# A change to a kernel

A Trainium2 kernel in raw Bass. Each change is traced through the code before it is run; then its result is given, and at the end why.

## The inputs

The reference program's inputs, by name, type and shape:

~~~text
x: float32 [8, 1024, 512]
condB_zX: float32 [8]
condB_zY: float32 [8]
condB_zR: float32 [8]
itok_B_0_2: int32 [8]
itok_B_0_7: int32 [8]
itok_B_0_6: int32 [8]
L1_cond_W1: float32 [512, 128]
L1_cond_b1: float32 [128]
L1_cond_v: float32 [128]
L2_cond_weight: float32 [8, 512, 512]
L2_cond_bias: float32 [8, 512]
L3_cond_down_w: float32 [8, 512, 128]
L3_cond_down_b: float32 [8, 128]
L3_cond_up_w: float32 [8, 128, 512]
L3_cond_up_b: float32 [8, 512]
L3_cond_ln_g: float32 [8, 512]
L3_cond_ln_b: float32 [8, 512]
~~~

## The kernel

This version passes the check below. Parts that the changes do not touch are left out, as marked.

~~~python
from contextlib import ExitStack
import numpy as np
import concourse.bass as bass
from concourse import mybir
F32 = mybir.dt.float32
F32R = mybir.dt.float32r
I32 = mybir.dt.int32
ALU = mybir.AluOpType
ACT = mybir.ActivationFunctionType
AX = mybir.AxisListType
P = 128
BIG = -1.0e30
EPS = 1e-5
TABLE = 7
Z_X, Z_Y, CENTRE, MINUS_R, IS_PREFIX, IS_POSTFIX, IS_CLOZE = range(7)
def wait_past(eng, sem, count):
    if isinstance(count, int) and count <= 0:
        return
    eng.wait_ge(sem, count)
class Chain:
    def __init__(self, sem, per_batch):
        self.sem, self.per_batch, self.n = sem, per_batch, 0
    def start(self):
        assert self.n in (0, self.per_batch)
# ... lines 25 to 30 left out
def build(nc, x, condB_zX, condB_zY, condB_zR, itok_B_0_2, itok_B_0_7, itok_B_0_6,
          L1_W1, L1_b1, L1_v, L2_w, L2_b, L3_dw, L3_db, L3_uw, L3_ub, L3_g, L3_b, out):
    B, S, D = x.shape
    A = L1_W1.shape[1]
    NJ = S // P
    KD = D // P
    NC = NJ // 2
    NSUB, NPROF = L2_w.shape[0], L3_dw.shape[0]
# ... lines 39 to 42 left out
    YB, XB, OB = 3, 2, 4
    with ExitStack() as ctx:
        def sb(name, shape, dt=F32):
            return ctx.enter_context(nc.sbuf_tensor(name, shape, dt))
        def ps(name, cols):
            return ctx.enter_context(nc.psum_tensor(name, [P, cols], F32))
        def sem(name):
            return ctx.enter_context(nc.semaphore(name))
        ident = sb("ident", [P, P])
        masks = sb("masks", [P, 3, MASK])
        rows_on = sb("rows_on", [P, 2, P], F32R)
# ... lines 54 to 62 left out
        xn = sb("xn", [P, NC, 2, D + 2])
        xu = sb("xu", [P, NC, 2, D])
        xd = sb("xd", [P, 2, 2, D])
# ... lines 66 to 74 left out
        x2f = sb("x2f", [P, 2, S])
        x1, x1t, x2h, x2l = [], [], [], []
        for q in range(2):
            with nc.sbuf_tensor(f"x1t{q}", [P, KD, S], F32) as a:
                x1t.append(a)
            x2l.append(sb(f"x2l{q}", [P, KD, S], F32R))
            with nc.sbuf_tensor(f"x1{q}", [P, KD, NJ, P], F32) as a:
                x1.append(a)
            x2h.append(sb(f"x2h{q}", [P, KD, S], F32R))
        wn = sb("wn", [P, KD, D])
        wth = sb("wth", [P, KD, D], F32R)
        wtl = sb("wtl", [P, KD, D], F32R)
# ... lines 87 to 89 left out
        wu = sb("wu", [P, D])
        wuh = sb("wuh", [P, 2, D], F32R)
        wul = sb("wul", [P, 2, D], F32R)
        b_col = sb("b_col", [P, KD])
        bd_col = sb("bd_col", [P, 1])
        bz = sb("bz", [P, 1])
        rows = sb("rows", [P, D])
# ... lines 97 to 102 stand in the diff
        x3 = sb("x3", [P, XB, D])
        o_sb = sb("o_sb", [P, OB, D])
        strip = o_sb[:, 0, 0:P + 2]
        beside = o_sb[:, 0, 2 * P:3 * P]
        ends = o_sb[0:2 * NJ, 1:3, :].rearrange("p i (j m) -> p (i j) m", m=P)
        edges = o_sb[0:2 * NJ, 3, :]
        own0 = x2f[:, :, :].rearrange("p i (j d) -> p i j d", j=2)
        stats = sb("stats", [P, OB, 6])
        mv = sb("mv", [P, OB, 2])
        norm = sb("norm", [P, 2 * OB + 2])
        ve, rstd = norm[:, 0:OB], norm[:, OB:2 * OB]
        minus_half, carrier = norm[:, 2 * OB:2 * OB + 1], norm[:, 2 * OB + 1:2 * OB + 2]
        ys = [ps(f"y{i}", D) for i in range(YB)]
        NF = 5
        front_ps = ctx.enter_context(nc.psum_tensor("front_ps", [P, NF, 512], F32))
        pair_a = front_ps[:, 0:2, :].rearrange("p b n -> p (b n)")
        pair_b = front_ps[:, 2:4, :].rearrange("p b n -> p (b n)")
        cbank = front_ps[:, 4, :]
# ... lines 121 to 127 stand in the diff
        GROUP_BANK = ((0, 1, 2), (3, 4, 2))
        GROUP_ORDER = (2, 0, 1)
        NG = len(GROUPS)
# ... lines 131 to 160 left out
        around = sem("around")
        own_done = sem("own_done")
        l0_done = sem("l0_done")
        xt_ps = sem("xt_ps")
        x1t_ready = sem("x1t_ready")
# ... lines 166 to 180 left out
        alb_ready = sem("alb_ready")
        pt_ready = sem("pt_ready")
        p_mm = sem("p_mm")
# ... lines 184 to 189 stand in the diff
        vl_ready = sem("vl_ready")
        bz_ps = sem("bz_ps")
        bz_ready = sem("bz_ready")
        wt_ps = sem("wt_ps")
        wth_ready = sem("wth_ready")
        wtl_ready = sem("wtl_ready")
# ... lines 196 to 200 left out
        z_ps = sem("z_ps")
        zf_ready = sem("zf_ready")
        zl_ready = sem("zl_ready")
# ... lines 204 to 209 stand in the diff
        y_free = sem("y_free")
        last_sum = sem("last_sum")
        last_stored = [sem(f"last_stored{i}") for i in range(OB)]
        mv_ready = sem("mv_ready")
        ve_ready = sem("ve_ready")
        rstd_ready = sem("rstd_ready")
        scaled = sem("scaled")
# ... lines 217 to 221 left out
        x_loaded = [sem(f"x_loaded{c}") for c in range(NC)]
        below_added = [sem(f"below_added{c}") for c in range(NC)]
        base_stored = [sem(f"base_stored{i}") for i in range(XB)]
        stored = [sem(f"stored{i}") for i in range(OB)]
        CREDIT = NJ
        LAST, FIRST_LAST = B - 1, 2
        SEEDED = (1, 3, 4, 5, 6, 7)
        CONST_DMAS, SCALAR_DMAS, CONST_MADE = 3, 4, 3
        X_DMAS = [5] + [2] * (NC - 1)
        BELOW_DMAS = [1] * (NC - 1) + [4]
# ... lines 232 to 246 left out
        def _(sp):
# ... lines 248 to 251 left out
            def load_scalars():
                for q, z in enumerate((condB_zX, condB_zY, condB_zR)):
                    sp.dma_start(raw3[:, q, :], spread(z)).then_inc(scalars_in, 16)
                sp.dma_start(tok_i[:, :], spread(itok_B_0_2)).then_inc(scalars_in, 16)
            def load_first(c):
                r0 = c * 2 * P
                sp.dma_start(xn[:, c, :, 1:D + 1], x[0:1, r0:r0 + 2 * P, :].rearrange(
# ... lines 259 to 268 left out
            def load_x(n, c):
                r0, size = c * 2 * P, 2 * P
                wait_past(sp, l0_done, NC * (n - 1) + c + 1)
# ... lines 272 to 285 left out
                get(xn[:, c, :, 1:D + 1], r0, r0 + size)
# ... lines 287 to 289 left out
            def load_rows(n):
                subject = token(itok_B_0_7, n, NSUB)
# ... lines 292 to 298 stand in the diff
                sp.dma_start(wu[:, :], L3_uw[bass.ds(profile, 1), :, :].rearrange("s p h -> p (s h)")
                             ).then_inc(up_loaded, 16)
            def load_linear(n):
                subject = token(itok_B_0_7, n, NSUB)
                profile = token(itok_B_0_6, n, NPROF)
                wait_past(sp, wt_ps, 3 * n)
                wait_past(sp, bz_ps, n)
                sp.dma_start(wn[:, :, :], L2_w[bass.ds(subject, 1), :, :].rearrange(
                    "s (k p) h -> p (s k) h", p=P)).then_inc(wt_loaded, 16)
                sp.dma_start(wd[:, :, :], L3_dw[bass.ds(profile, 1), :, :].rearrange(
                    "s (k p) h -> p (s k) h", p=P)).then_inc(wt_loaded, 16)
                sp.dma_start(b_col[:, :], L2_b[bass.ds(subject, 1), :].rearrange(
                    "s (k p) -> p (s k)", p=P), allow_slow_non_contiguous=True).then_inc(wt_loaded, 16)
                wait_past(sp, bz_ready, n)
                sp.dma_start(bd_col[:, :], L3_db[bass.ds(profile, 1), :].rearrange("s p -> p s")
                             ).then_inc(wt_loaded, 16)
            def load_scale(n, q):
                profile = token(itok_B_0_6, n, NPROF)
                wait_past(sp, y_free, NJ * (n - 1) + CREDIT)
                sp.dma_start(g_row[:, q, :], L3_g[bass.ds(profile, 1), :].to_broadcast([P, D])
                             ).then_inc(g_loaded, 16)
            def load(n, q):
# ... lines 321 to 323 left out
                for c in range(NC):
# ... lines 325 to 336 left out
            for c in range(NC):
# ... lines 338 to 345 left out
        def _(pool):
# ... lines 347 to 382 left out
            def add_below(m, c):
                r0, size = c * 2 * P, 2 * P
                pool.wait_ge(x_loaded[c], 16 * X_DMAS[c] * m + 16)
                def add(dst, lo, hi):
# ... lines 387 to 391 left out
                    pool.dma_start(dst, src, accum_op=ALU.add).then_inc(below_added[c], 16)
                if c == NC - 1:
                    add(xu[:, c, 0, :], r0 + 1, r0 + 1 + P)
                    add(xu[0:112, c, 1, :], r0 + P + 1, r0 + P + 113)
                    add(xu[112:P - 1, c, 1, :], r0 + P + 113, S)
                    add(xu[P - 1:P, c, 1, :], S - 2, S - 1)
                else:
                    add(xu[:, c, :, :], r0 + 1, r0 + 1 + size)
            def left_and_right(m, c):
                pool.wait_ge(halo, NC * m + c + 1)
                wait_past(pool, l0_done, NC * m + c - 1)
                pool.tensor_tensor(xd[:, c % 2, :, :], xn[:, c, :, 0:D], xn[:, c, :, 2:D + 2],
                                   ALU.add).then_inc(pool_a, 1)
            def first_left_and_right(c):
                pool.wait_ge(halo, c + 1)
                wait_past(pool, scaled_rows, c - 1)
                pool.tensor_tensor(xd[:, c % 2, :, :], xn[:, c, :, 0:D], xn[:, c, :, 2:D + 2],
                                   ALU.add).then_inc(pool_a, 1)
            def bias_rest(n, q):
                pool.wait_ge(wul_ready, n + 1)
                pool.wait_ge(bias_h, n + 1)
                rest = bias[P // 2:P, q, :]
                pool.tensor_tensor(rest, rows[P // 2:P, :], rest.bitcast(F32),
                                   ALU.subtract).then_inc(bias_ready, 1)
                pool.wait_ge(bias_ready, n + 1)
            def root(b, t):
                r = t % OB
# ... lines 419 to 424 stand in the diff
                pool.dma_start(out[bass.ds(b, 1), blk(t), :].rearrange("b p d -> p (b d)"),
                               o_sb[:, t % OB, :], accum_op=ALU.add).then_inc(stored[t % OB], 16)
            def left_and_right_behind(m, c):
                pool.wait_ge(around, NC * (m - 1) + c)
                left_and_right(m, c)
            def rest_up(n, q):
                pool.wait_ge(wuh_ready, n + 1)
# ... lines 432 to 437 stand in the diff
                                   ALU.subtract).then_inc(x2l_ready, 1)
            def program(b, n, m, q):
                if n is None and m is None:
                    root(b, 1)
                    finish(b, 0)
                    root(b, 2)
                    finish(b, 1)
# ... lines 445 to 447 left out
                if n is None and b is None:
                    for c in range(NC):
# ... lines 450 to 458 left out
                if m is not None:
                    add_below(m, 0)
                    add_below(m, 1)
                    add_below(m, 2)
# ... lines 463 to 509 stand in the diff
            diagonals()
            run(pool, program)
        @block.tensor
        def _(pe):
            mm = pe.matmul
            def split_product(dst, parts, first, last):
                for q, (lhs, rhs) in enumerate(parts):
                    ins = mm(dst, lhs, rhs, start=first and q == 0, stop=last and q == len(parts) - 1,
                             skip_group_check=True)
# ... lines 519 to 525 stand in the diff
                    for j in range(2):
                        ins = pe.transpose(pair[:, k * 2 * P + j * P:k * 2 * P + (j + 1) * P],
                                           x1[q][:, k, 2 * c + j, :], ident[:, :])
                ins.then_inc(xt_ps, 1)
            def sum_rows(t):
# ... lines 531 to 533 left out
                mm(row_ps[t], beside, xn[:, t // 2, t % 2, 1:D + 1], start=True, stop=False, skip_group_check=True)
# ... lines 535 to 537 left out
                mm(row_ps[t], ends[:, t, :], edges, start=False, stop=True, skip_group_check=True
                   ).then_inc(rows_summed, 1)
            def score_hidden(n, q, h):
# ... lines 541 to 547 stand in the diff
                ins.then_inc(h_ps, 1)
            def spread_scores(n, h):
                pe.wait_ge(th_ready, 2 * n + h + 1)
                pe.wait_ge(x1t_ready, NC * n + 3)
                mm(pair_b[:, half(h)], v_col[:, 0:1].to_broadcast([P, P]), th[:, half(h)], start=True, stop=True
                   ).then_inc(sc_ps, 1)
            def scores_by_row(n):
                pe.wait_ge(th_ready, 2 * n + 2)
                for j in range(NJ):
                    ins = mm(SN[:, j:j + 1], th[:, blk(j)], v_col[:, :], start=True, stop=True)
                ins.then_inc(sn_ps, 1)
            def down_through_w(n):
                pe.wait_ge(wn_ready, n + 1)
                pe.wait_ge(th_ready, 2 * n + 2)
                for hb in range(KD):
                    for ob in range(KD):
                        ins = mm(pair_a[:, blk(hb)], wn[:, ob, blk(hb)], wd[:, ob, :],
                                 start=ob == 0, stop=ob == KD - 1)
                ins.then_inc(v_ps, 1)
                for ob in range(KD):
                    ins = mm(BZ, wd[:, ob, :], b_col[:, ob:ob + 1], start=ob == 0, stop=ob == KD - 1)
                ins.then_inc(bz_ps, 1)
            def block_sums(n):
                pe.wait_ge(ex_ready, n + 1)
                mm(ZG, ones[:, :], E_ROW, start=True, stop=True).then_inc(g_ps, 1)
            def transpose_w(n, part):
                if part == 0:
# ... lines 575 to 581 stand in the diff
                                           wn[:, ob, blk(hb)], ident[:, :])
                ins.then_inc(wt_ps, 1)
            def transpose_p(n, h):
# ... lines 585 to 587 left out
                for j in range(4 * h, 4 * h + 4):
                    ins = pe.transpose(pair_a[:, blk(j)], pn[:, blk(j)], ident[:, :])
                ins.then_inc(pt_ps, 1)
            def transpose_alpha(n):
                pe.wait_ge(al_ready, n + 1)
                pe.wait_ge(sb_read, 2 * n + 2)
                for j in range(NJ):
                    ins = pe.transpose(pair_b[:, blk(j)], AL[:, j:j + 1].to_broadcast([P, P]), ident[:, :])
                ins.then_inc(al_ps, 1)
            def pool_blocks(n, q, k, groups):
                for g in groups:
                    j0, j1 = GROUPS[g]
                    last = [NG * u + GROUP_ORDER.index(v) for u in range(k) for v in range(NG)
                            if GROUP_BANK[u % 2][v] == GROUP_BANK[k % 2][g]]
                    if last:
                        pe.wait_ge(x2s, KD * NG * n + max(last) + 1)
# ... lines 604 to 607 left out
                    for j in range(j0, j1):
                        o = (j - j0) * (P + 1)
                        ins = mm(front_ps[:, GROUP_BANK[k % 2][g], o:o + P + 1], x1[q][:, k, j, :],
                                 pt[:, j, :], start=True, stop=True)
                if g == NG - 1:
                    ins.then_inc(p_mm, 1)
            def adapter_down(n, q):
                pe.wait_ge(x2s, KD * NG * n + 3 * NG)
                pe.wait_ge(vl_ready, n + 1)
# ... lines 617 to 623 stand in the diff
                    if k == KD - 1:
                        ins.then_inc(z_ps, 1)
            def linear(b, q, t):
                y = ys[t % YB]
                if t == 0:
                    pe.wait_ge(bias_ready, b + 1)
                if t == 0:
                    pe.wait_ge(y_free, NJ * b + before(t, YB) + 1 + CREDIT)
                    mm(y[:, :], rows_on[:, 0, :], bias[:, q, :], start=True, stop=False, skip_group_check=True)
# ... lines 633 to 636 left out
                for k in range(KD):
                    if t == 0 and k != 1:
                        pe.wait_ge(wtl_ready, 3 * b + (1, 1, 2, 3)[k])
                    ins = split_product(y[:, :], (
                        (x2h[q][:, k, blk(t)], wth[:, k, :]), (x2h[q][:, k, blk(t)], wtl[:, k, :]),
                        (x2l[q][:, k, blk(t)], wth[:, k, :])), False, k == KD - 1)
                ins.then_inc(y_ps, 1)
            def spread_bias(n, q):
                pe.wait_ge(bias_ready, n + 1)
# ... lines 646 to 651 stand in the diff
                if t == 0:
# ... lines 653 to 659 stand in the diff
                ins.then_inc(u_ps, 1)
            def program(b, n, m, q):
                if n is None and m is None:
# ... lines 663 to 672 left out
                if n is None and b is None:
                    pe.wait_ge(dve_setup, 1)
                    for _ in range(3):
                        mm(cbank, rows[:, 0:P], rows[:, :], start=True, stop=True)
# ... lines 677 to 747 left out
                if n is not None:
                    adapter_up(n, q, 0)
                    adapter_up(n, q, 1)
# ... lines 751 to 756 stand in the diff
                    block_sums(m)
                if n is not None:
                    linear(n, q, 2)
# ... lines 760 to 765 left out
        def _(act):
            def copy(dst, src):
                return act.activation(dst, src, ACT.Identity)
            def reflect(m, c):
                act.wait_ge(x_loaded[c], 16 * X_DMAS[c] * m + 16)
                copy(xn[:, c, :, 0:D + 2:D + 1], xn[:, c, :, 2:D:D - 3]).then_inc(halo, 1)
            def scale_rows(m, c):
                act.wait_ge(cur_ready, m + 1)
                act.wait_ge(below_added[c], 16 * BELOW_DMAS[c] * m)
                act.activation(xu[:, c, :, :], xu[:, c, :, :], ACT.Identity,
                               scale=cur[:, Z_Y:Z_Y + 1]).then_inc(scaled_rows, 1)
            def scale_sides(c):
                act.wait_ge(pool_a, c + 1)
                act.activation(xu[:, c, :, :], xd[:, c % 2, :, :], ACT.Identity,
                               scale=cur[:, Z_X:Z_X + 1]).then_inc(scaled_rows, 1)
            def first_centre(c):
                act.wait_ge(cur_ready, 1)
                wait_past(act, l0_done, c - 1)
                act.activation(own0[:, c % 2, :, :], xn[:, c, :, 1:D + 1], ACT.Identity,
                               bias=cur[:, CENTRE:CENTRE + 1], scale=cur[:, MINUS_R:MINUS_R + 1]
                               ).then_inc(c_done, 1)
            def centre(m, c):
                act.wait_ge(around, NC * (m - 1) + c + 1)
                act.activation(xd[:, c % 2, :, :], xn[:, c, :, 1:D + 1], ACT.Identity,
                               bias=cur[:, CENTRE:CENTRE + 1], scale=cur[:, MINUS_R:MINUS_R + 1]
                               ).then_inc(c_done, 1)
            def keep_x1t(n, q, c):
                act.wait_ge(xt_ps, NC * n + c + 1)
                wait_past(act, y_ps, NJ * (n - 2) + 2 * c + 2)
                pair = (pair_b, pair_a)[c % 2]
                copy(x1t[q][:, :, c * 2 * P:(c + 1) * 2 * P],
                     pair[:, :].rearrange("p (k q) -> p k q", k=KD)).then_inc(x1t_ready, 1)
            def hidden(n, h):
                wait_past(act, p_mm, KD * n)
                act.wait_ge(h_ps, 2 * n + h + 1)
                act.activation(th[:, half(h)], hidden_ps[h], ACT.Tanh,
                               bias=b1_col[:, 0:1]).then_inc(th_ready, 1)
# ... lines 803 to 812 left out
            def round_v(n):
                act.wait_ge(v_ps, n + 1)
                wait_past(act, z_ps, 2 * n)
                copy(vh[:, :, :], pair_a[:, 0:KD * P].rearrange("p (k q) -> p k q", k=KD)
                     ).then_inc(vh_ready, 1)
            def round_w(n, part):
# ... lines 819 to 821 left out
                copy(wth[:, lo:hi, :], w_ps[part].rearrange("p (k q) -> p k q", k=hi - lo)
                     ).then_inc(wth_ready, 1)
            def round_up(n, q):
                act.wait_ge(up_loaded, 16 * n + 16)
                wait_past(act, y_free, NJ * (n - 1) + CREDIT)
                copy(wuh[:, q, :], wu[:, :]).then_inc(wuh_ready, 1)
            def round_bias(n, q):
                act.wait_ge(row_loaded, 96 * n + 96)
                wait_past(act, y_free, NJ * (n - 1) + CREDIT)
                copy(bias[:, q, :], rows[:, :]).then_inc(bias_h, 1)
            def keep_p(n, h):
                act.wait_ge(pt_ps, 2 * n + h + 1)
                if h == 0:
                    copy(pt[:, :, P], E_ROW)
                copy(pt[:, 4 * h:4 * h + 4, 0:P], pair_a[:, half(h)].rearrange("p (j l) -> p j l", l=P)
                     ).then_inc(pt_ready, 1)
            def keep_alpha(n):
                act.wait_ge(al_ps, n + 1)
                wait_past(act, x2s, KD * NG * n)
                copy(alb[:, :], pair_b[:, :]).then_inc(alb_ready, 1)
            def round_x2(n, q, k):
                act.wait_ge(x2s, NG * (KD * n + k + 1))
                copy(x2h[q][:, k, :], x2f[:, k % 2, :]).then_inc(x2h_ready, 1)
            def adapter_relu(n, h):
# ... lines 846 to 848 left out
                act.activation(zf[:, half(h)], pair_a[:, half(h)], ACT.Relu,
                               bias=bz[:, 0:1]).then_inc(zf_ready, 1)
                act.activation(zh[:, half(h)], pair_a[:, half(h)], ACT.Relu,
                               bias=bz[:, 0:1]).then_inc(zf_ready, 1)
# ... lines 853 to 858 stand in the diff
                copy(ys[t % YB][:, :], bias_all[:, :]).then_inc(y_seeded, 1)
            def keep_x3(b, t):
                act.wait_ge(y_ps, NJ * b + t + 1)
                act.wait_ge(base_stored[t % XB], 16 * (NJ // XB * b + t // XB) + 16)
                copy(x3[:, t % XB, :], ys[t % YB][:, :]).then_inc(x3_ready, 1)
            def scale(b, t):
                o = o_sb[:, t % OB, :]
                act.wait_ge(rstd_ready, NJ * b + t + 1)
                act.wait_ge(y_free, NJ * b + t + 1 + CREDIT)
                act.activation(o, o, ACT.Identity, scale=rstd[:, t % OB:t % OB + 1]).then_inc(scaled, 1)
# ... lines 869 to 872 left out
            def keep_last_x3(t):
                act.wait_ge(y_ps, NJ * LAST + t + 1)
                if t - XB >= FIRST_LAST:
                    act.wait_ge(last_sum, t - XB - FIRST_LAST + 1)
                else:
                    act.wait_ge(base_stored[t % XB], 16 * (NJ // XB * LAST + t // XB) + 16)
                copy(x3[:, t % XB, :], ys[t % YB][:, :]).then_inc(x3_ready, 1)
            def store_last(t):
                act.wait_ge(last_sum, t - FIRST_LAST + 1)
                act.dma_start(out[LAST:LAST + 1, blk(t), :].rearrange("b p d -> p (b d)"),
                              o_sb[:, t % OB, :]).then_inc(last_stored[t % OB], 16)
            def program(b, n, m, q):
                if n is None and m is None:
# ... lines 886 to 888 left out
                    scale(b, 1)
# ... lines 890 to 928 left out
                if b is not None:
                    keep_x3(b, 2)
                    store_base(b, 2)
# ... lines 932 to 938 stand in the diff
                    reflect(m, 2)
                    reflect(m, 3)
# ... lines 941 to 947 left out
                if b is not None:
                    keep_x3(b, 4)
                    store_base(b, 4)
# ... lines 951 to 972 stand in the diff
                    round_x2(n, q, 3)
                if b is not None:
# ... lines 975 to 993 left out
                    seed(n, 1)
                if m is not None:
# ... lines 996 to 1009 stand in the diff
                if m is not None:
                    hidden(m, 0)
                    keep_x1t(m, 1 - q, 2)
                    keep_x1t(m, 1 - q, 3)
# ... lines 1014 to 1020 stand in the diff
            run(act, program)
            for q in range(OB):
                direct = len([t for t in range(FIRST_LAST, NJ) if t % OB == q])
                act.wait_ge(stored[q], 16 * (B * NJ // OB - direct) + 16)
                act.wait_ge(last_stored[q], 16 * direct)
        @block.vector
        def _(dve):
# ... lines 1028 to 1032 left out
            def make_table():
# ... lines 1034 to 1045 left out
                link(dve.tensor_copy(rows_on[:, :, :], rows_on_f[:, :, :]))
                dve.wait_ge(strip_made, 1)
                dve.tensor_tensor(beside, strip[:, 0:P], strip[:, 2:P + 2],
                                  ALU.add).then_inc(beside_made, 1)
# ... lines 1050 to 1053 left out
                link(dve.tensor_scalar(table[:, MINUS_R, :], zr, -1.0, None, ALU.mult))
# ... lines 1055 to 1057 left out
                link(dve.tensor_scalar(centre, zx, -2.0, 1.0, ALU.mult, ALU.add))
# ... lines 1059 to 1062 left out
                dve.tensor_tensor(cloze, cloze, table[:, IS_POSTFIX, :], ALU.subtract).then_inc(table_made, 1)
                dve.wait_ge(table_made, 1)
            def take_scalars(n):
                opening.start()
                wait_past(dve, c_done, NC * n)
# ... lines 1068 to 1078 left out
            def add_around(m, c):
                dve.wait_ge(scaled_rows, NC * m + c + 1)
                dve.wait_ge(pool_a, NC * m + c + 1)
                dve.scalar_tensor_tensor(out=xu[:, c, :, :], in0=xd[:, c % 2, :, :], scalar=cur[:, Z_X:Z_X + 1],
                                         in1=xu[:, c, :, :], op0=ALU.mult, op1=ALU.add
                                         ).then_inc(around, 1)
# ... lines 1085 to 1093 left out
            def first_times_x(c):
                dve.wait_ge(c_done, c + 1)
                dve.tensor_tensor(own0[:, c % 2, :, :], own0[:, c % 2, :, :], xn[:, c, :, 1:D + 1],
                                  ALU.mult).then_inc(own_done, 1)
            def first_diffuse(q, c):
                dve.wait_ge(own_done, c + 1)
                dve.tensor_tensor(x1[q][:, :, 2 * c:2 * c + 2, :].rearrange("p k j i -> p j k i"),
                                  own0[:, c % 2, :, :].rearrange("p j (k i) -> p j k i", i=P),
                                  xu[:, c, :, :].rearrange("p j (k i) -> p j k i", i=P),
                                  ALU.add).then_inc(l0_done, 1)
            def times_x(m, c):
                dve.wait_ge(c_done, NC * m + c + 1)
                dve.tensor_tensor(xd[:, c % 2, :, :], xd[:, c % 2, :, :], xn[:, c, :, 1:D + 1],
                                  ALU.mult).then_inc(own_done, 1)
            def diffuse(m, q, c):
                dve.wait_ge(own_done, NC * m + c + 1)
                wait_past(dve, y_ps, NJ * (m - 2) + 2 * c + 2)
                dve.tensor_tensor(x1[q][:, :, 2 * c:2 * c + 2, :].rearrange("p k j i -> p j k i"),
                                  xd[:, c % 2, :, :].rearrange("p j (k i) -> p j k i", i=P),
                                  xu[:, c, :, :].rearrange("p j (k i) -> p j k i", i=P),
                                  ALU.add).then_inc(l0_done, 1)
# ... lines 1115 to 1133 left out
            def maxima(n):
# ... lines 1135 to 1150 left out
                dve.tensor_scalar(NEGM, M, -1.0, None, ALU.mult).then_inc(negm_ready, 1)
                dve.tensor_tensor(ARG[:, NJ + NB:], MCAR, M, ALU.subtract).then_inc(arg_ready, 1)
            def rest_v(n):
                dve.wait_ge(vh_ready, n + 1)
                dve.tensor_tensor(vl[:, :, :], pair_a[:, 0:KD * P].rearrange("p (k q) -> p k q", k=KD),
                                  vh[:, :, :].bitcast(F32), ALU.subtract).then_inc(vl_ready, 1)
            def block_weights(n):
# ... lines 1158 to 1162 left out
                dve.tensor_reduce(CC[:, 0:NJ], prod[:, 0, :, :], AX.X, ALU.add).then_inc(cc_ready, 1)
            def row_weights(n):
                dve.wait_ge(cc_ready, n + 1)
                front.mark(dve.tensor_tensor(ZT, ALH, CC[:, 0:NJ], ALU.mult))
                dve.wait_ge(p_exp, n + 1)
                front.wait(dve, n)
                front.mark(dve.tensor_tensor(ZT2, ZT, ZD, ALU.add))
                front.wait(dve, n)
                front.mark(dve.tensor_tensor(ZT, ZT2, mask[:, P + NB:MASK], ALU.mult))
# ... lines 1172 to 1175 left out
                dve.tensor_tensor(AL, ALH, RZ, ALU.mult).then_inc(al_ready, 1)
            def probabilities(n, h):
                for j in range(4 * h, 4 * h + 4):
                    ins = dve.scalar_tensor_tensor(out=pn[:, blk(j)], in0=pn[:, blk(j)],
                                                   scalar=RZ[:, j:j + 1], in1=ident[:, :],
                                                   op0=ALU.mult, op1=ALU.add)
                ins.then_inc(pn_ready, 1)
            def adapter_bias(n):
                dve.wait_ge(bz_ps, n + 1)
                wait_past(dve, zf_ready, 4 * n)
                dve.tensor_tensor(bz[:, :], BZ, bd_col[:, :], ALU.add).then_inc(bz_ready, 1)
            def rest_w(n, part):
                lo, hi = W_PARTS[part][0], W_PARTS[part][-1] + 1
                dve.wait_ge(wth_ready, 3 * n + part + 1)
                dve.tensor_tensor(wtl[:, lo:hi, :], w_ps[part].rearrange("p (k q) -> p k q", k=hi - lo),
                                  wth[:, lo:hi, :].bitcast(F32), ALU.subtract).then_inc(wtl_ready, 1)
            def carry_products(n, k):
                dve.wait_ge(p_mm, KD * n + k + 1)
                for g, (j0, j1) in enumerate(GROUPS):
                    sums = front_ps[:, GROUP_BANK[k % 2][g], 0:(j1 - j0) * (P + 1)].rearrange(
                        "p (o i c) -> p o i c", o=1, c=P + 1)[:, :, :, P]
                    ins = dve.tensor_tensor(prod[:, k % 2, :, j0:j1], sums.to_broadcast([P, NJ, j1 - j0]),
                                            by_j(KAP)[:, :, j0:j1], ALU.mult)
# ... lines 1199 to 1201 left out
            def carry_sums(n, k):
                front.wait(dve, n)
                front.mark(dve.tensor_reduce(carry(k), prod[:, k % 2, :, :], AX.X, ALU.add))
# ... lines 1205 to 1211 stand in the diff
                    front.wait(dve, n)
                j0, j1 = GROUPS[g]
                for j in range(j0, j1):
                    o = (j - j0) * (P + 1)
                    ins = dve.scalar_tensor_tensor(
# ... lines 1217 to 1222 stand in the diff
                                  ALU.subtract).then_inc(zl_ready, 1)
            def moments(b, t):
                r = t % OB
# ... lines 1226 to 1228 left out
                back.mark(dve.bn_stats(stats[:, r, :], ys[t % YB][:, :]))
# ... lines 1230 to 1233 left out
                if isinstance(b, int) and b == LAST and t - OB >= FIRST_LAST:
                    dve.wait_ge(last_stored[t % OB], 16)
                else:
                    dve.wait_ge(stored[t % OB], 16 * (NJ // OB * b + t // OB) + 16)
                dve.tensor_scalar(ve[:, r:r + 1], mv[:, r, 1:2], EPS, None, ALU.add).then_inc(ve_ready, 1)
            def subtract_mean(b, q, t):
                dve.wait_ge(g_loaded, 16 * b + 16)
                dve.scalar_tensor_tensor(out=o_sb[:, t % OB, :], in0=ys[t % YB][:, :],
                                         scalar=mv[:, t % OB, 0:1], in1=g_row[:, q, :],
                                         op0=ALU.subtract, op1=ALU.mult).then_inc(y_free, 1)
            def sum_last(t):
                dve.wait_ge(rstd_ready, NJ * LAST + t + 1)
                dve.wait_ge(x3_ready, NJ * LAST + t + 1)
                dve.wait_ge(y_free, NJ * LAST + t + 1 + CREDIT)
                o = o_sb[:, t % OB, :]
                dve.scalar_tensor_tensor(out=o, in0=o, scalar=rstd[:, t % OB:t % OB + 1], in1=x3[:, t % XB, :],
                                         op0=ALU.mult, op1=ALU.add).then_inc(last_sum, 1)
            def program(b, n, m, q):
# ... lines 1252 to 1327 left out
                    add_carry(n, 3, 0)
                    add_carry(n, 3, 1)
# ... lines 1330 to 1335 stand in the diff
                    rest_w(n, 0)
                if m is not None:
# ... lines 1338 to 1372 left out
            dve.sem_inc(y_free, CREDIT)
# ... lines 1374 to 1393 left out
~~~

## The check

Each version is built for the chip and then run in the instruction-level simulator with its race detector on. The run must end, and the outputs must be finite and agree with the reference within bounds. A version can fail by a data race, a semaphore race, a deadlock, NaN or inf, wrong values, a read of memory that it has not written, or a refusal by the build. The simulator fills memory that was never written with NaN and refuses most reads of bytes that still belong to an earlier tile.

## Change 1, to the kernel above

~~~diff
--- before.py
+++ after.py
@@ -97,6 +97,7 @@
         bias = sb("bias", [P, 2, D], F32R)
         g_row = sb("g_row", [P, 2, D])
         bias_all = sb("bias_all", [P, D])
+        delta = sb("delta", [P, D])
         zf = x2f[:, 0, :]
         zh = sb("zh", [P, S], F32R)
         zl = sb("zl", [P, S], F32R)
@@ -121,7 +122,7 @@
         hidden_ps = (cbank, pair_a[:, 0:512])
         row_ps = [ys[0][:, :], ys[1][:, :], ys[2][:, :], cbank, ys[0][:, :], ys[1][:, :], ys[2][:, :], ys[0][:, :]]
         W_PARTS = ((0, 1), (2,), (3,))
-        w_ps = (pair_b, cbank, pair_a[:, 0:D])
+        w_ps = (pair_b, cbank, cbank)
         SN, ZG = cbank[:, 0:NJ], cbank[:, NJ:2 * NJ]
         BZ = pair_a[:, 512:513]
         GROUPS = ((0, 3), (3, 6), (6, 8))
@@ -184,6 +185,7 @@
         x2s = sem("x2s")
         x2h_ready = sem("x2h_ready")
         x2l_ready = sem("x2l_ready")
+        x2l_last = sem("x2l_last")
         wn_ready = sem("wn_ready")
         v_ps = sem("v_ps")
         vh_ready = sem("vh_ready")
@@ -204,6 +206,8 @@
         y_ps = sem("y_ps")
         bias_ps = sem("bias_ps")
         bias_kept = sem("bias_kept")
+        delta_ps = sem("delta_ps")
+        delta_kept = sem("delta_kept")
         y_seeded = sem("y_seeded")
         x3_ready = sem("x3_ready")
         u_ps = sem("u_ps")
@@ -292,7 +296,9 @@
                 profile = token(itok_B_0_6, n, NPROF)
                 wait_past(sp, bias_ready, n)
                 sp.wait_ge(table_made, 1)
-                for i, (a, token_value) in enumerate(((L3_ub, profile), (L3_b, profile), (L2_b, subject))):
+                shift_first = (L3_ub, L3_b) if n == LAST else (L3_b, L3_ub)
+                for i, (a, token_value) in enumerate(((shift_first[0], profile), (shift_first[1], profile),
+                                                      (L2_b, subject))):
                     for p in (i, P // 2 + i):
                         sp.dma_start(rows[p:p + 1, :], a[bass.ds(token_value, 1), :]).then_inc(row_loaded, 16)
                 wait_past(sp, wul_ready, n)
@@ -419,6 +425,13 @@
                 pool.wait_ge(ve_ready, NJ * b + t + 1)
                 pool.tensor_tensor(rstd[:, r:r + 1], ve[:, r:r + 1], minus_half[:, :],
                                    ALU.pow).then_inc(rstd_ready, 1)
+            def close(b, t):
+                o = o_sb[:, t % OB, :]
+                pool.wait_ge(rstd_ready, NJ * b + t + 1)
+                pool.wait_ge(y_free, NJ * b + t + 1 + CREDIT)
+                pool.wait_ge(delta_kept, b + 1)
+                pool.scalar_tensor_tensor(out=o, in0=o, scalar=rstd[:, t % OB:t % OB + 1], in1=delta[:, :],
+                                          op0=ALU.mult, op1=ALU.add).then_inc(scaled, 1)
             def finish(b, t):
                 pool.wait_ge(scaled, NJ * b + t + 1)
                 pool.wait_ge(base_stored[t % XB], 16 * (NJ // XB * b + t // XB) + 32)
@@ -432,6 +445,7 @@
                 pool.tensor_tensor(wul[:, q, :], wu[:, :], wuh[:, q, :].bitcast(F32),
                                    ALU.subtract).then_inc(wul_ready, 1)
             def rest_x2(n, q, k):
+                assert k < KD - 1
                 pool.wait_ge(x2h_ready, KD * n + k + 1)
                 pool.wait_ge(x2s, NG * (KD * n + k + 1))
                 pool.tensor_tensor(x2l[q][:, k, :], x2f[:, k % 2, :], x2h[q][:, k, :].bitcast(F32),
@@ -463,47 +477,57 @@
                     add_below(m, 3)
                 if b is not None:
                     finish(b, 0)
+                    close(b, 1)
                     root(b, 2)
                 if m is not None:
                     left_and_right(m, 0)
                 if b is not None:
                     finish(b, 1)
                     root(b, 3)
+                    close(b, 2)
                 if m is not None:
                     left_and_right_behind(m, 1)
                 if n is not None:
                     rest_x2(n, q, 0)
                 if b is not None:
+                    finish(b, 2)
+                    close(b, 3)
                     root(b, 4)
                 if n is not None:
                     rest_x2(n, q, 1)
                 if b is not None:
-                    finish(b, 2)
+                    finish(b, 3)
+                    close(b, 4)
                 if n is not None:
                     rest_x2(n, q, 2)
-                if b is not None:
-                    finish(b, 3)
-                if n is not None:
-                    rest_x2(n, q, 3)
                 if b is not None:
                     finish(b, 4)
                     root(b, 5)
                 if m is not None:
                     left_and_right(m, 2)
-                if b is not None:
+                    pool.wait_ge(around, NC * (m - 1) + 2)
+                if b is not None:
+                    close(b, 5)
                     root(b, 6)
+                    finish(b, 5)
                 if m is not None:
                     left_and_right(m, 3)
                 if b is not None:
                     root(b, 7)
-                    finish(b, 5)
+                if m is not None:
+                    pool.wait_ge(l0_done, NC * m + NC)
+                if b is not None:
+                    close(b, 6)
                     finish(b, 6)
+                    close(b, 7)
                     finish(b, 7)
                 if n is not None:
                     root(n, 0)
                 if m is not None:
                     rest_up(m, 1 - q)
                     bias_rest(m, 1 - q)
+                if n is not None and n != LAST:
+                    close(n, 0)
             def open_slots():
                 for slot in range(OB):
                     pool.dma_start(o_sb[0:1, slot, :], L3_g[0:1, :]).then_inc(stored[slot], 16)
@@ -519,7 +543,7 @@
                 return ins
             def transpose_x1(n, q, c):
                 pe.wait_ge(l0_done, NC * n + c + 1)
-                wait_past(pe, *((wtl_ready, 3 * n - 2), (wtl_ready, 3 * n), (x1t_ready, NC * n + 1),
+                wait_past(pe, *((wtl_ready, 3 * n - 2), (zf_ready, 4 * n), (x1t_ready, NC * n + 1),
                                 (x1t_ready, NC * n + 2))[c])
                 pair = (pair_b, pair_a)[c % 2]
                 for k in range(KD):
@@ -541,7 +565,7 @@
                 pe.wait_ge(x1t_ready, NC * n + 2 * h + 2)
                 if h == 0:
                     wait_past(pe, x2s, KD * NG * n)
-                    wait_past(pe, wtl_ready, 3 * n - 1)
+                    wait_past(pe, wtl_ready, 3 * n)
                 for k in range(KD):
                     ins = mm(hidden_ps[h], w1[:, k, :], x1t[q][:, k, half(h)],
                              start=k == 0, stop=k == KD - 1)
@@ -575,7 +599,7 @@
                     pe.wait_ge(x2s, KD * NG * (n + 1))
                 for hb in W_PARTS[part]:
                     if hb == 3:
-                        pe.wait_ge(zf_ready, 4 * n + 4)
+                        pe.wait_ge(wtl_ready, 3 * n + 2)
                     for ob in range(KD):
                         ins = pe.transpose(w_ps[part][:, (hb - W_PARTS[part][0]) * D + ob * P:
                                                       (hb - W_PARTS[part][0]) * D + (ob + 1) * P],
@@ -617,7 +641,7 @@
                 for h, ks in ((0, (0, 1, 2)), (1, (0, 1, 2)), (0, (3,)), (1, (3,))):
                     for k in ks:
                         if h == 0:
-                            pe.wait_ge(x2l_ready, KD * n + k + 1)
+                            pe.wait_ge(*((x2l_last, n + 1) if k == KD - 1 else (x2l_ready, (KD - 1) * n + k + 1)))
                         ins = split_product(pair_a[:, half(h)], (
                             (vh[:, k, :], x2h[q][:, k, half(h)]), (vl[:, k, :], x2h[q][:, k, half(h)]),
                             (vh[:, k, :], x2l[q][:, k, half(h)])), k == 0, k == KD - 1)
@@ -646,6 +670,9 @@
                 pe.wait_ge(y_free, NJ * n + before(2, YB) + 1 + CREDIT)
                 mm(ys[2][:, :], rows_on[:, 0, :], bias[:, q, :], start=True, stop=False, skip_group_check=True
                    ).then_inc(bias_ps, 1)
+            def spread_delta(n, q):
+                pe.wait_ge(y_free, NJ * n + 1 + CREDIT)
+                mm(ys[0][:, :], rows_on[:, 1, :], bias[:, q, :], start=True, stop=True).then_inc(delta_ps, 1)
             def adapter_up(b, q, t):
                 y = ys[t % YB]
                 pe.wait_ge(x3_ready, NJ * b + t + 1)
@@ -653,7 +680,8 @@
                     pe.wait_ge(wul_ready, b + 1)
                 if t % (NJ // 2) == 0:
                     pe.wait_ge(zl_ready, 2 * b + t // (NJ // 2) + 1)
-                mm(y[:, :], rows_on[:, 1, :], bias[:, q, :], start=False, stop=False, skip_group_check=True)
+                if b == LAST:
+                    mm(y[:, :], rows_on[:, 1, :], bias[:, q, :], start=False, stop=False, skip_group_check=True)
                 ins = split_product(y[:, :], (
                     (zh[:, blk(t)], wuh[:, q, :]), (zh[:, blk(t)], wul[:, q, :]),
                     (zl[:, blk(t)], wuh[:, q, :])), False, True)
@@ -751,6 +779,9 @@
                 if m is not None:
                     score_hidden(m, 1 - q, 1)
                     spread_scores(m, 0)
+                if n is not None and n != LAST:
+                    spread_delta(n, q)
+                if m is not None:
                     spread_scores(m, 1)
                     scores_by_row(m)
                     down_through_w(m)
@@ -853,6 +884,10 @@
             def keep_bias(n):
                 act.wait_ge(bias_ps, n + 1)
                 copy(bias_all[:, :], ys[2][:, :]).then_inc(bias_kept, 1)
+            def keep_delta(n):
+                act.wait_ge(delta_ps, n + 1)
+                wait_past(act, scaled, NJ * n)
+                copy(delta[:, :], ys[0][:, :]).then_inc(delta_kept, 1)
             def seed(b, t):
                 act.wait_ge(bias_kept, b + 1)
                 act.wait_ge(y_free, NJ * b + before(t, YB) + 1 + CREDIT)
@@ -932,7 +967,6 @@
                     keep_x3(b, 3)
                     store_base(b, 3)
                     seed(b, 4)
-                    scale(b, 1)
                 if m is not None:
                     reflect(m, 0)
                     reflect(m, 1)
@@ -951,22 +985,18 @@
                     seed(b, 5)
                 if n is not None:
                     round_x2(n, q, 0)
-                if b is not None:
-                    scale(b, 2)
                 if n is not None:
                     round_x2(n, q, 1)
                 if m is not None:
                     scale_rows(m, 1)
                 if b is not None:
                     seed(b, 6)
-                    scale(b, 3)
                     keep_x3(b, 5)
                     store_base(b, 5)
                 if n is not None:
                     round_x2(n, q, 2)
                 if b is not None:
                     seed(b, 7)
-                    scale(b, 4)
                     keep_x3(b, 6)
                     store_base(b, 6)
                 if n is not None:
@@ -996,14 +1026,9 @@
                     centre(m, 2)
                     keep_x1t(m, 1 - q, 1)
                     centre(m, 3)
-                if b is not None:
-                    scale(b, 5)
-                    scale(b, 6)
                 if n is not None:
                     keep_x3(n, 0)
                     store_base(n, 0)
-                if b is not None:
-                    scale(b, 7)
                 if n is not None:
                     keep_x3(n, 1)
                     store_base(n, 1)
@@ -1014,7 +1039,7 @@
                     round_up(m, 1 - q)
                     hidden(m, 1)
                 if n is not None:
-                    scale(n, 0)
+                    scale(n, 0) if n == LAST else keep_delta(n)
                     seed(n, 3)
                 if m is not None:
                     round_bias(m, 1 - q)
@@ -1205,7 +1230,7 @@
             def add_carry(n, k, g):
                 if g == GROUP_ORDER[0]:
                     wait_past(dve, x2h_ready, KD * n + k - 1)
-                    wait_past(dve, x2l_ready, KD * n + k - 1)
+                    wait_past(dve, *((x2l_last, n) if k == 1 else (x2l_ready, (KD - 1) * n + max(k - 1, 0))))
                     if k == 0:
                         dve.wait_ge(alb_ready, n + 1)
                         wait_past(dve, zl_ready, 2 * n)
@@ -1217,6 +1242,11 @@
                         out=x2f[:, k % 2, blk(j)], in0=alb[:, blk(j)], scalar=carry(k)[:, j:j + 1],
                         in1=front_ps[:, GROUP_BANK[k % 2][g], o:o + P], op0=ALU.mult, op1=ALU.add)
                 ins.then_inc(x2s, 1)
+            def rest_x2_last(n, q):
+                dve.wait_ge(x2h_ready, KD * n + KD)
+                dve.wait_ge(x2s, KD * NG * (n + 1))
+                dve.tensor_tensor(x2l[q][:, KD - 1, :], x2f[:, (KD - 1) % 2, :],
+                                  x2h[q][:, KD - 1, :].bitcast(F32), ALU.subtract).then_inc(x2l_last, 1)
             def rest_z(n, h):
                 dve.wait_ge(zf_ready, 4 * n + 2 * h + 2)
                 dve.tensor_tensor(zl[:, half(h)], zf[:, half(h)], zh[:, half(h)].bitcast(F32),
@@ -1330,6 +1360,8 @@
                 if b is not None:
                     moments(b, 5)
                     subtract_mean(b, 1 - q, 5)
+                if n is not None:
+                    rest_x2_last(n, q)
                 if m is not None:
                     diffuse(m, 1 - q, 0)
                 if n is not None:
~~~

### Trace

1. Hunks in order, using D=512, KD=4, NJ=8, NC=4, and YB, XB, OB = 3, 2, 4.
 - `delta`, a [P, 512] fp32 SBUF tensor (2 KiB per partition).
 - `w_ps[2]` moves from `pair_a` to `cbank`.
 - New semaphores `x2l_last`, `delta_ps`, `delta_kept`.
 - `load_rows`: rows 0 and 1 swap `L3_ub` and `L3_b` except when `n == LAST`.
 - Pool gains `close`, an assert in `rest_x2`, and a new program order with waits on `around` and `l0_done`.
 - PE waits change in `transpose_x1`, `score_hidden`, `transpose_w`, `adapter_down`.
 - PE gains `spread_delta` into `ys[0]`; `adapter_up` adds the row product only for LAST.
 - ACT gains `keep_delta` and loses `scale(b,1..7)`; `scale(n,0)` stays for LAST.
 - DVE gains `rest_x2_last` and a changed `add_carry` wait.

2. Does moving `w_ps[2]` lose an order? Part 1 writes `cbank`. ACT reads it in `round_w`; DVE reads it in `rest_w(n,1)`, which first waits `wth_ready >= 3n+2`. Part 2 now waits `wtl_ready, 3n+2`, so both readers have finished. The next writer is `score_hidden` h=0 of batch n+1: `wait_past(pe, wtl_ready, 3 * n)` is 3(n+1) there, meaning all three parts of n are read. `transpose_x1` c=1 writes `pair_a`, whose last readers are now the four relu activations per batch. `(zf_ready, 4 * n)` for n+1 counts all four. `BZ` in `pair_a` is read before `bz_ready`, which supplies the relu's bias. `pair_b` keeps its wait 3n-2, part 0 of the earlier batch. These close.

3. Split counts of `x2l`. Pool increments `x2l_ready` three times per batch, for k=0,1,2; DVE increments `x2l_last` once.
 - `adapter_down`, n=0: 1, 2, 3, then `x2l_last` 1. n=5: 16, 17, 18, then 6.
 - `add_carry` writes `x2f[:, k % 2]`. k=0 needs k=2 of n-1: 3n. k=1 needs k=3 of n-1: `x2l_last >= n`. k=2 needs 3n+1; k=3 needs 3n+2. The expression `(KD - 1) * n + max(k - 1, 0)` gives exactly these, and `wait_past` skips zero.
 - `zf` lies over `x2f` slot 0. The relu's input comes from `adapter_down`, which waited for k=2's rest. No count is off.

4. Data of `rest_x2_last`: it waits `x2h_ready, 4n+4` and `x2s, 12(n+1)`, so both inputs are complete. It writes `x2l[q][:, 3, :]`, the bytes of the old `x1t[q]`. All 12 `x2s` increments follow the score path that read `x1t`. The next `keep_x1t` into that slot waits `y_ps`. DVE has the operands in SBUF.

5. Can its position deadlock? It stands behind `subtract_mean(b, 1 - q, 5)`, hence behind `adapter_up(b,5)`, while `adapter_down(n)` needs it. ACT's `round_x2(n, q, 3)` already followed `keep_x3(b, 6)`, so k=3 already needed `linear(b,6)`. The printed tail has `adapter_up(n,q,1)` before `linear(n,q,2)`; whether `adapter_up(b,5)` also comes before `linear(b,6)` is not printed. PE lines 677 to 747, which would settle it, are left out. No cycle shows.

6. Arithmetic of the bias change. The constants of `rows_on` are left out. The swap and the name `delta` fit selector 0 taking rows 1 and 2, and selector 1 taking row 0 minus row 1.
 - Non-LAST: y starts with L2_b + L3_ub and is stored as base. LN sees base plus the up projection. `delta` = L3_b - L3_ub; base + LN + delta leaves L2_b + L3_b + LN.
 - LAST: base has L3_b, and the extra matmul adds L3_ub - L3_b before LN.
 Both give the same formula, under that reading.

7. `spread_delta`: does `ys[0]` still hold live data? It waits `y_free, 8n+1+CREDIT`, that is `subtract_mean(n,0)` done. ACT's `keep_x3(n,0)` read earlier, since `adapter_up` waits `x3_ready`. `keep_delta` waits `delta_ps`. `seed(n,3)` rewrites `ys[0]` next on ACT, and the Trainium skill states ACT's queue is strict FIFO. `start=True` covers the bank on all four quadrants and sets the written-bits, so t=3's accumulation onto the seed still adds. `bias[:, q, :]` was completed before `linear` t=0 by its `bias_ready` wait, and the next `round_bias` into that q comes after `keep_delta` on ACT. This closes.

8. Does `spread_delta` block PE in a cycle? It needs DVE's `subtract_mean(n,0)`; `adapter_up(n,q,0)` is already issued above it. `moments(n,0)` needs `stored[0]` from `finish(b,4)`, early on Pool. A cycle arises if DVE waits for `spread_scores(m,1)`, or for anything behind it on PE, before `subtract_mean(n,0)`; lines 1338 to 1372 are left out. Open, with no printed contradiction.

9. `close`: the operands are `o_sb`, `rstd`, `delta`, all SBUF, so GpSimd touches no PSUM. The Trainium skill does not say whether GpSimd refuses this instruction form. `rstd` has an explicit wait on `rstd_ready`, which the GPSIMD page demands where cores could differ. `o_sb` comes from `y_free`, `delta` from `delta_kept >= b+1`.
 - Order of `scaled`: close(n,0) ends one iteration, close(b,1)..close(b,7) follow, so t's count is 8b+t+1 in order.
 - At LAST, ACT's `scale(LAST,0)` also increments. It waits `rstd_ready` of `root(LAST,0)`, which Pool issues after `finish(LAST-1,7)`, which waited for close 7. The two engines' increments are ordered.
 - `delta` reuse: `keep_delta(n)` waits `scaled >= 8n`, so every close of n-1 has read it.
 - `rstd` slots: `root(b,4)` is behind close 0, 5 behind 1, 6 behind 2, 7 behind 3, root(n,0) behind close 4.

10. Pool's new waits, middle trip. `close(b,1)` needs `subtract_mean(b,1)`; `root(b,2)` follows. `rest_x2(n,1)` already came behind `root(b,4)`, hence moments of 4, so close(b,3) adds no later event. close(b,4) before `rest_x2(n,2)` needs the matching subtraction for t=4. `left_and_right(m,2)` needs `diffuse(m,0)`, which follows `subtract_mean(b,5)`; for its `stored` count that needs `finish(b,1)`. `around >= 4(m-1)+2` needs `add_around(m,1)`, whose `pool_a` input is already issued. `l0_done >= 4m+4` comes after `left_and_right(m,3)`. `finish(b,5)` precedes it, so `stored[1]` for n,1 is not held.

11. Removed ACT scales: their `y_free` waits go. `seed`, `round_up`, and `round_bias` carry their own `y_free` waits, and `keep_x3` has `base_stored`. The `stored` waits in `moments` still guard `o_sb`. Closed.

12. Is `n == LAST` safe? `moments` tests `isinstance(b, int) and b == LAST`, so a batch index may be a loop value. If `load_rows` for the last batch ran with a loop value, `n == LAST` could not choose the LAST order of its rows while the program is traced, and `adapter_up`'s LAST form needs that order. `run` and `load` are left out, so this stays unproved.

13. Space grows 2 KiB; the total cannot be formed. Forecast: the printed counts, banks and buffers are consistent, so a pass is likelier. The riskiest new access is `spread_delta` into `ys[0]`, closed by its `y_free` wait and by ACT's FIFO from `keep_delta` to `seed(n,3)`. Remaining risks are a cycle through unseen program order and the LAST comparison.

Verdict before the run: it passes the check (chance of passing: 66 in 100).

### Result

The version was refused by the build.

~~~text
ValueError: I-1214: Engine Pool is invalid for TensorScalarPtr instruction. Must be DVE. A scalar_tensor_tensor runs only on the Vector engine (DVE), and the compiler refuses the program. Use nc.vector.scalar_tensor_tensor
  line 535, in _: run(pool, program)
  line 244, in run: program(None, 0, 1, 0)
  line 530, in program: close(n, 0)
  line 433, in close: pool.scalar_tensor_tensor(out=o, in0=o, scalar=rstd[:, t % OB:t % OB + 1], in1=delta[:, :],
~~~

## Trying a fix

The message refuses `TensorScalarPtr` on Pool: `scalar_tensor_tensor` runs only on DVE. Its call chain is `run` -> `program(None, 0, 1, 0)` -> `close(n, 0)`. Change 1 brought the instruction in with `close`, which is the first Pool work to form o times `rstd` plus `delta`. Step 9 checked its SBUF operands and semaphores, and left the engine's instruction form open. The other printed `scalar_tensor_tensor` calls are on `dve`. A repair has to supply the product and the sum in a form that Pool accepts. `root` already uses `pool.tensor_tensor`, so two of those keep the work on Pool and its order intact. The sum reads what the product writes, so a completion wait must stand between them, as after `bias_rest`. `close` takes t=0 to 7 of each batch before LAST, so a new semaphore reaches `NJ * b + t + 1`.

~~~diff
--- before.py
+++ after.py
@@ -209,4 +209,5 @@
         delta_ps = sem("delta_ps")
         delta_kept = sem("delta_kept")
+        close_scaled = sem("close_scaled")
         y_seeded = sem("y_seeded")
         x3_ready = sem("x3_ready")
@@ -431,6 +432,8 @@
                 pool.wait_ge(y_free, NJ * b + t + 1 + CREDIT)
                 pool.wait_ge(delta_kept, b + 1)
-                pool.scalar_tensor_tensor(out=o, in0=o, scalar=rstd[:, t % OB:t % OB + 1], in1=delta[:, :],
-                                          op0=ALU.mult, op1=ALU.add).then_inc(scaled, 1)
+                pool.tensor_tensor(o, o, rstd[:, t % OB:t % OB + 1].to_broadcast([P, D]),
+                                   ALU.mult).then_inc(close_scaled, 1)
+                pool.wait_ge(close_scaled, NJ * b + t + 1)
+                pool.tensor_tensor(o, o, delta[:, :], ALU.add).then_inc(scaled, 1)
             def finish(b, t):
                 pool.wait_ge(scaled, NJ * b + t + 1)
~~~

Both instructions are `tensor_tensor` on SBUF operands, so the refused form is gone. The wait orders the product before the sum, and `scaled` still rises once, after the sum, so `finish` and `keep_delta` keep their counts. The new risks are the broadcast of `rstd` as a Pool tensor operand and the one added semaphore. Faults that the build refusal may have hidden weigh more: the left-out program order, and perhaps the LAST row order under a loop value. Chance of passing: 62 in 100.

The patched version failed with a data race.

~~~text
RaceCondition: Single-core race (core 0)
WRITE(y0) without proper synchronization with prior op READ(y0) which is Activation instruction #71, but this WRITE is only synchronized with Activation instructions through #68.
Prior Instruction I-5140 : ACT Activation wait:S[delta_ps]>=1 out=[dt.float32@delta_set:[[512, 128], [1, 512]]] in=[dt.float32@y0_set:[[512, 128], [1, 512]], 0, 1, 0] func=ActivationFunctionType.Identity  update:S[delta_kept]++1
Current Instruction I-5143 : ACT Activation wait:S[y_free]>=9 out=[dt.float32@y0_set:[[512, 128], [1, 512]]] in=[dt.float32@bias_all_set:[[512, 128], [1, 512]], 0, 1, 0] func=ActivationFunctionType.Identity  update:S[y_seeded]++1
~~~

### A second try, on top of the first

The build refusal is gone, and a race that it hid now shows. The prior instruction, I-5140, is `keep_delta`: it waits `delta_ps >= 1`, reads y0 and increments `delta_kept`. The current one, I-5143, is `seed(n, 3)` at n=0: `NJ * b + before(3, YB) + 1 + CREDIT` is 0 + 0 + 1 + 8, the printed `y_free >= 9`. Change 1 put `keep_delta` before it. That `y_free` count stands for `subtract_mean(n, 0)`, which precedes `spread_delta`, so it says nothing of the later read, and `bias_kept` says nothing either. Steps 7 and 13 relied on the ACT queue; the check demands a wait or an explicit drain. The write needs the completion of the copy, `delta_kept >= n + 1`. Placed at the end of `keep_delta`, the wait stands only in batches that have a delta and covers every later ACT write.

~~~diff
--- before.py
+++ after.py
@@ -892,4 +892,5 @@
                 wait_past(act, scaled, NJ * n)
                 copy(delta[:, :], ys[0][:, :]).then_inc(delta_kept, 1)
+                act.wait_ge(delta_kept, n + 1)
             def seed(b, t):
                 act.wait_ge(bias_kept, b + 1)
~~~

`keep_delta` runs once per batch before LAST, so its own increment makes the count n + 1 and the wait cannot block by itself. `seed(n, 3)` then follows the finished read of y0. The later product into y0 has its seed to wait for. No buffer or semaphore is added. Remaining risks are a race or deadlock later in the trips, through the left-out order, and the form of the rows when LAST is loaded under a loop value. Chance of passing: 66 in 100.

The patched version passed the check.

The run confirms both patches together; it was not run on a chip. They cure the build refusal and, for the check, the race on y0. Given up is the single Pool instruction: each `close` now has two and a wait between them. No run tested the `close_scaled` wait alone. The second forecast's "has its seed to wait for" is a guess: no printed line of `linear` waits on `y_seeded`. The first try says that a repair has to use a form that Pool accepts; that is too strict, since the message itself names `nc.vector.scalar_tensor_tensor`, so moving the work to DVE was another way. No run shows whether a chip would need the wait on `delta_kept` between the two ACT instructions.

## Why change 1 failed

The first rule comes from the build's message: `scalar_tensor_tensor` runs only on the Vector engine. The operands, their memory and the waits play no part in the refusal. Before the change ACT's `scale` did the multiplication as an activation, so Pool had no such form to issue.

The refusal hid a second fault. The check asks for a wait or an explicit drain between a compute instruction's read and a later compute write of the same bytes even when one engine does both; its position in the queue is not taken as completion. Before the change the last ACT read of `ys[0]` ahead of `seed(n, 3)` was `keep_x3(n, 0)`. PE waits `x3_ready` for it in `adapter_up`, and the `y_free` count that `seed` waits for comes from `subtract_mean(n, 0)`, which likely follows that PE work through left-out waits. `keep_delta` reads after that count, so nothing covered it. The `ys[2]` pair, `keep_bias` and `seed`, has `bias_kept` for this purpose.

On a chip. The build refuses this version, so no program exists and nothing reaches a chip.

The trace in hindsight. Step 9 went wrong. It left open whether GpSimd refuses the instruction form, went on to semaphores, and step 13 left the point out of its risks. Every printed `scalar_tensor_tensor` in the passing kernel is issued by `dve` (`add_around`, `probabilities`, `add_carry`, `subtract_mean`, `sum_last`), while the printed Pool compute is `tensor_tensor` only. No printed line had tried this pair of engine and instruction.

Step 7 went wrong too, and step 13 repeated it: the handover of `ys[0]` from `keep_delta` to `seed(n,3)` was closed by ACT's FIFO alone. For these two ACT instructions the check does not take issue order alone as completion, and the first patched version failed on this handover. The step could have compared it with `keep_bias`, whose reader and next writer on ACT are joined by `bias_kept`.

Step 12's doubt about LAST did not come true in the check: the patched version left those lines as they were and passed.

To carry over. When a change moves an instruction form to another engine, check that the engine accepts that form, apart from operands and waits: `scalar_tensor_tensor` is refused on Pool, while `tensor_tensor` with the `mult` and `add` used here builds there. When a change adds a compute instruction that reads a buffer, the next writer needs, for the check, a wait that counts that read or something ordered after its completion, even on the same engine, where an explicit drain between them also serves.
